# A change to a kernel

A Trainium2 kernel in Tile. Each change is traced through the code before it is run; then its result is given, and at the end why.

## The inputs

From the reference program:

~~~python
kernel_name = 'mk_conv_attn_hybrid_d2_conv_nchw256_c1d509'
~~~

The reference program's inputs, by name, type and shape:

~~~text
x: float32 [8, 256, 32, 32]
L0_conv_wq: float32 [4, 64, 64]
L0_conv_wk: float32 [4, 64, 64]
L0_conv_wv: float32 [4, 64, 64]
L0_conv_w_off_dw: float32 [64, 1, 6, 6]
L0_conv_b_off_dw: float32 [64]
L0_conv_w_off_pw: float32 [2, 64]
L0_conv_cpb_w1: float32 [64, 2]
L0_conv_cpb_b1: float32 [64]
L0_conv_cpb_w2: float32 [64, 64]
L0_conv_cpb_b2: float32 [64]
L0_conv_cpb_w3: float32 [1, 64]
L0_conv_cpb_b3: float32 [1]
L0_conv_w_out: float32 [256, 256]
L0_conv_b_out: float32 [256]
L1_attn_q_weight: float32 [256, 256]
L1_ffn_router_w: float32 [8, 256]
L1_ffn_w1: float32 [8, 256, 256]
L1_ffn_b1: float32 [8, 256]
L1_ffn_w2: float32 [8, 256, 256]
L1_ffn_b2: float32 [8, 256]
~~~

## The kernel

This version passes the check below. Parts that the changes do not touch are left out, as marked.

~~~python
from contextlib import ExitStack
import numpy as np
import concourse.bass as bass
import concourse.tile as tile
from concourse import mybir
from concourse._compat import with_exitstack
F32 = mybir.dt.float32
I32 = mybir.dt.int32
AF = mybir.ActivationFunctionType
ALU = mybir.AluOpType
AX = mybir.AxisListType
PSUM = bass.MemoryType.PSUM
P = 128
C = 256
H = W = 32
N = H * W
NJ = 64
KS = 6
E = 8
Q = 256
EPS = 1e-5
LARGE, SMALL = 256, 128
def tiles_of(slots):
    return (2 * N + E * (slots - 1)) // slots
TILES = tiles_of(SMALL) + 1
ROWS = max(tiles_of(LARGE) * LARGE, TILES * SMALL)
_PAR = [
    ("wq", 256), ("wk", 256), ("wv", 256), ("wo", 512), ("w2", 128), ("z3", 47),
    ("dw", 36), ("dwb", 1), ("pw", 4), ("w1x", 1), ("w1y", 1), ("cb1", 1), ("cb2", 1), ("cb3", 1),
    ("bo", 2), ("rw", 64),
]
_CST = [
    ("ident", 128), ("gavg", 128), ("base", 128), ("basef", 128),
    ("gq", 1), ("cx", 1), ("cy", 8), ("rev", 8),
    ("one", 1), ("before", 128), ("full", 8), ("upto", E * E), ("tiles", TILES), ("form", 12),
]
def _columns(spec):
    at, out = 0, {}
    for name, n in spec:
        out[name] = slice(at, at + n)
        at += n
    return out, at
PAR, NPAR = _columns(_PAR)
CST, NCST = _columns(_CST)
STEPS = 128
TURNS = STEPS // 2
def second_form(b, table, n):
    return n % 2 == 1
def in_order(tc, free):
    last, loose = {}, {}
    def after(ins, before):
        tc.add_manual_dep(
            ins, before.name,
            mybir.DependencyInfo(mybir.DependencyClass.NoSync, mybir.DependencyReason.DATA),
            reason="in order",
        )
    for ins in tc.nc.cur_bb.bb.instructions:
        before, others = last.get(ins.engine), loose.setdefault(ins.engine, [])
        if before is not None and (ins.name in free or not others):
            after(ins, before)
        if ins.name in free:
            others.append(ins)
        else:
            for other in others:
                after(ins, other)
            others.clear()
            last[ins.engine] = ins
@with_exitstack
def tile_conv_attn_hybrid(ctx: ExitStack, tc: tile.TileContext, x, par, qw, w1, w2_, cst, out):
    nc = tc.nc
    NB = x.shape[0]
    cpool = ctx.enter_context(tc.tile_pool(name="const", bufs=1))
    one = ctx.enter_context(tc.tile_pool(name="one", bufs=1))
    small = ctx.enter_context(tc.tile_pool(name="small", bufs=2))
    t8 = ctx.enter_context(tc.tile_pool(name="t8", bufs=7))
    t2 = ctx.enter_context(tc.tile_pool(name="t2", bufs=12))
    hpool = ctx.enter_context(tc.tile_pool(name="h", bufs=1))
    w1pool = ctx.enter_context(tc.tile_pool(name="w1", bufs=2))
    w2pool = ctx.enter_context(tc.tile_pool(name="w2", bufs=2))
    abpool = ctx.enter_context(tc.tile_pool(name="ab", bufs=2))
    dram = ctx.enter_context(tc.tile_pool(name="dram", bufs=3, space=bass.MemoryType.DRAM))
    ps_s = ctx.enter_context(tc.tile_pool(name="ps_s", bufs=1, space=PSUM))
    ps_h = ctx.enter_context(tc.tile_pool(name="ps_h", bufs=2, space=PSUM))
    ps_a = ctx.enter_context(tc.tile_pool(name="ps_a", bufs=1, space=PSUM))
    ps_m = ctx.enter_context(tc.tile_pool(name="ps_m", bufs=2, space=PSUM))
    def big(name):
        return t8.tile([P, 2, N], F32, tag="t8", name=name)
    def low(name, shape=(P, 2, Q)):
        return t2.tile(list(shape), F32, tag="t2", name=name)
    def psum(name):
        return ps_m.tile([P, 512], F32, tag="ps", name=name)
    def tokens(name):
        return big(name).rearrange("p a (m d) -> p (a m) d", d=C)
    still = ps_a.tile([P, 512], F32, tag="still", name="still")
# ... lines 95 to 99 left out
    def xin(b):
        return x[b].rearrange("(k p) h w -> p k (h w)", p=P)
    xb0 = big("xb")
    nc.sync.dma_start(out=xb0, in_=xin(0))
    cs = cpool.tile([P, NCST], F32, name="cs")
    nc.scalar.dma_start(out=cs, in_=cst)
    pr_ = cpool.tile([P, NPAR], F32, name="pr_")
    nc.scalar.dma_start(out=pr_, in_=par)
    qwt = cpool.tile([P, 2, C], F32, name="qwt")
    nc.sync.dma_start(out=qwt, in_=qw.rearrange("(k p) e -> p k e", p=P))
    def par_(name):
        return pr_[:, PAR[name]]
    def cst_(name):
        return cs[:, CST[name]]
    ident = cst_("ident")
    wq = par_("wq").rearrange("p (k o) -> p k o", k=2)
    wk = par_("wk").rearrange("p (k o) -> p k o", k=2)
    wv = par_("wv").rearrange("p (k o) -> p k o", k=2)
    wo = par_("wo").rearrange("p (k o) -> p k o", k=2)
    rw = par_("rw").rearrange("p (k e) -> p k e", k=2)
    base = cst_("base")
    rev = cst_("rev")
    pw = par_("pw")
    pwf = cpool.tile([P, 4, 32], F32, name="pwf")
    nc.vector.tensor_copy(pwf, pw.unsqueeze(2).to_broadcast([P, 4, 32]))
    frames = [cpool.tile([P, 36, 2, W + 2], F32, name=f"qp{n}") for n in range(2)]
    for qp in frames:
        nc.gpsimd.memset(qp, 0.0)
    c3s = [cpool.tile([P, 2, 2, 16], F32, name=f"c3{n}") for n in range(2)]
    for c3 in c3s:
        nc.gpsimd.memset(c3, 0.0)
    kvd = cpool.tile([P, 2, P], F32, name="kvd")
    nc.gpsimd.memset(kvd, 0.0)
    nw1y = cpool.tile([P, 1], F32, name="nw1y")
    nc.vector.tensor_scalar(nw1y, par_("w1y"), -1.0, None, ALU.mult)
    ncb2 = cpool.tile([P, 1], F32, name="ncb2")
    nc.vector.tensor_scalar(ncb2, par_("cb2"), -1.0, None, ALU.mult)
    lin_ = cpool.tile([P, 2], F32, name="lin_")
    lp = psum("lin")
    nc.tensor.matmul(lp[:, 0:1], lhsT=par_("w2"), rhs=par_("w1y"), start=True, stop=True)
    nc.vector.tensor_copy(lin_[:, 0:1], lp[:, 0:1])
    nc.vector.tensor_copy(lin_[:, 1:2], par_("cb2"))
    lp = psum("lin")
    nc.tensor.matmul(
        lp[:, 0:2], lhsT=par_("z3")[:, 15:16].to_broadcast([P, P]), rhs=lin_, start=True, stop=True
    )
    lin = cpool.tile([P, 2, 12], F32, name="lin")
    nc.vector.tensor_scalar(lin[:, 0], cst_("form"), lp[:, 0:1], None, ALU.mult)
    nc.vector.tensor_scalar(lin[:, 1], cst_("form"), lp[:, 1:2], par_("cb3"), ALU.mult, ALU.add)
    def inside(qp, k, h):
        return qp.rearrange("p (f r) k x -> p r f k x", f=4)[:, 4 * h : 4 * h + 4, :, k, 1 : W + 1]
    def halves(h):
        return slice(h * 512, (h + 1) * 512)
    def quarter(q):
        return slice(q * Q, (q + 1) * Q)
    def run(steps):
        for _ in steps:
            pass
    xss = [nc.dram_tensor(f"xs{n}", [ROWS, C], F32, kind="Internal").ap() for n in range(2)]
    power = cpool.tile([P, 8], F32, name="power")
    nc.vector.memset(power, -0.5)
    sents = set()
    zero = low("zero", (P, C))
    nc.vector.memset(zero, 0.0)
    run0, run1, run2 = (cpool.tile([P, 14, E], F32, name=f"run{n}") for n in range(3))
    for r in (run0, run1, run2):
        nc.vector.memset(r, 0.0)
    chosen = run0[:, 5:14]
    ends = cpool.tile([P, 9], F32, name="ends")
    nc.vector.memset(ends, 0.0)
    def prep(b, xb, st):
        qp = frames[b % 2]
        stats = small.tile([P, 2, 2, 6], F32, name="stats")
        mv = small.tile([P, 2, 2], F32, name="mv")
        gmean, dm = tiny[3][:, 0:2], tiny[3][:, 2:4]
        for k in range(2):
            for h in range(2):
                nc.vector.bn_stats(stats[:, k, h, :], xb[:, k, halves(h)])
            nc.vector.bn_aggr(mv[:, k, :], stats[:, k, :, :].rearrange("p h s -> p (h s)"))
            yield
        gm = psum("gm")
        nc.tensor.matmul(gm[:, 0:2], lhsT=cst_("gavg"), rhs=mv[:, :, 0], start=True, stop=True)
        nc.vector.tensor_copy(gmean, gm[:, 0:2])
        nc.vector.tensor_sub(dm, mv[:, :, 0], gm[:, 0:2])
        away = small.tile([P, 2], F32, name="away")
        nc.vector.tensor_sub(away, mv[:, :, 0], gm[:, 0:2])
        nc.vector.tensor_mul(dm, dm, away)
        nc.vector.tensor_add(mv[:, :, 1], dm, mv[:, :, 1])
        yield
        gv = psum("gv")
        nc.tensor.matmul(gv[:, 0:2], lhsT=cst_("gavg"), rhs=mv[:, :, 1], start=True, stop=True)
        grs = small.tile([P, 2], F32, name="grs")
        nc.vector.tensor_scalar(grs, gv[:, 0:2], EPS, None, ALU.add)
        yield
        nc.gpsimd.tensor_tensor(grs, grs, power[:, 0:2], ALU.pow)
        yield
        xn = xb
        for k in range(2):
            nc.vector.tensor_scalar(
                xn[:, k, :], xb[:, k, :], gmean[:, k : k + 1], grs[:, k : k + 1], ALU.subtract, ALU.mult
            )
            yield
        for k in range(2):
            for h in range(2):
                qs = psum("qs")
                nc.tensor.matmul(qs, lhsT=wq[:, k, :], rhs=xn[:, k, halves(h)], start=True, stop=True)
                nc.scalar.copy(inside(qp, k, h), qs.rearrange("p (r f x) -> p r f x", f=4, x=W))
            yield
        nonlocal convolving
        convolving = True
        oc = shared[:, 0:128].rearrange("p (y x) -> p y x", x=8)
        dw = par_("dw")
        for t in range(KS * KS):
            ky, kx = divmod(t, KS)
            row = (26, 0, 9, 18, 27, 1)[ky]
            tap = qp[:, row : row + 8].rearrange("p r k x -> p (r k) x")[:, :, kx : kx + 29 : 4]
            if t == 0:
                nc.vector.tensor_scalar(oc, tap, dw[:, 0:1], par_("dwb"), ALU.mult, ALU.add)
            else:
                nc.vector.scalar_tensor_tensor(oc, tap, dw[:, t : t + 1], oc, ALU.mult, ALU.add)
            if t % 3 == 2:
                yield
        oa = one.tile([P, 2, 8, 8], F32, name="oa")
        nc.scalar.activation(oa.rearrange("p k y x -> p y k x"), oc.rearrange("p (y k) x -> p y k x", k=2), AF.Gelu)
        convolving = False
        yield
        op = psum("op")
        for g in range(2):
            for c in range(2):
                nc.tensor.matmul(
                    op.rearrange("p (c k g y x) -> p c k g y x", c=2, k=2, g=2, x=8)[:, c, :, g, :, :],
                    lhsT=pw[:, 2 * g + c : 2 * g + c + 1].to_broadcast([P, P]), rhs=oa, start=True, stop=True,
                )
        opf = psum("opf")
        nc.tensor.matmul(
            opf[:, 0:128].rearrange("p (k y x) -> p k y x", k=2, x=8),
            lhsT=pwf.rearrange("p a x -> p (a x)"), rhs=oa, start=True, stop=True,
        )
        gk = one.tile([P, 640], F32, name="gk")
        nc.scalar.activation(gk[:, 0:512], op, AF.Tanh)
        nc.scalar.activation(gk[:, 512:640], opf[:, 0:128], AF.Tanh)
        yield
        for c in range(2):
            gc = gk[:, c * 256 : (c + 1) * 256].rearrange("p (n j) -> p n j", j=NJ)
            nc.vector.scalar_tensor_tensor(
                gc, gc, 4.0, base[:, c * NJ : (c + 1) * NJ].unsqueeze(1).to_broadcast([P, 4, NJ]), ALU.mult, ALU.add
            )
        nc.vector.scalar_tensor_tensor(gk[:, 512:640], gk[:, 512:640], 4.0, cst_("basef"), ALU.mult, ALU.add)
        nc.vector.tensor_scalar(gk, gk, 2.0 / 7.0, -1.0, ALU.mult, ALU.add)
        ft = one.tile([P, 2 * NJ], F32, name="ft")
        nc.vector.tensor_scalar(ft, gk[:, 512:640], -1.0, cst_("gq"), ALU.mult, ALU.add)
        yield
        fl = gk[:, 512:640]
        nc.scalar.activation(fl, ft, AF.Abs)
        nc.scalar.activation(fl, fl, AF.Ln, bias=1.0)
        yield
        nc.vector.tensor_scalar(ft, ft, 0.0, 2.0, ALU.is_ge, ALU.mult)
        nc.vector.scalar_tensor_tensor(ft, ft, -1.0, fl, ALU.add, ALU.mult)
        yield
        fp = psum("fp")
        nc.tensor.transpose(fp[:, 0:128], ft, ident)
        fr = ft.rearrange("p (c f) -> p c f", c=2)
        fpv = fp[:, 0:128].rearrange("p (g c x) -> p c g x", g=2, c=2)
        nc.vector.tensor_copy(fr[:, 0].rearrange("p (g x) -> p g x", g=2), fpv[:, 0])
        nc.vector.tensor_copy(
            fr[:, 1].rearrange("p (h g y) -> p h g y", h=2, g=2),
            fpv[:, 1].rearrange("p g (h y) -> p h g y", h=2),
        )
        fd = dram.tile([2, NJ, P], F32, name="fd")
        nc.sync.dma_start(out=fd.rearrange("k j f -> (k j) f"), in_=fr.rearrange("p c f -> p (c f)"))
        st["fd"] = fd
        c3 = c3s[b % 2]
        fdv = fd.rearrange("k (m q) (x h g y) -> q g m k h x y", q=4, x=2, h=2, g=2)
        for q in (2, 3):
            for g in range(2):
                r0 = 32 * q + 16 * g
                for k in range(2):
                    nc.sync.dma_start(out=c3[r0 : r0 + 16, k], in_=fdv[q, g, :, k, :, 1, :])
        yield
        nc.vector.tensor_scalar(gk[:, 0:512], gk[:, 0:512], 1.0, 16.0, ALU.add, ALU.mult)
        yield
        hx = gk[:, 0:256]
        nc.scalar.activation(hx, gk[:, 0:256], AF.Abs, bias=cst_("cx"))
        nc.scalar.activation(hx, hx, AF.Relu, bias=1.0, scale=-1.0)
        wt = big("wt")
        wt = wt.rearrange("p a (t f) -> p (a t) f", f=256)
        xt = big("xt")
        xt = xt.rearrange("p a (t k c) -> p (a t) k c", k=2, c=P)
        cy = cst_("cy")
        yield
        for t in range(0, 10, 2):
            if t:
                w2_ = wt[:, t - 2 : t, :]
                nc.gpsimd.tensor_tensor(w2_, w2_, hx.unsqueeze(1).to_broadcast([P, 2, 256]), ALU.mult)
            if t < 8:
                tp = psum("tp")
                tpv = tp.rearrange("p (t k c) -> p t k c", k=2, c=P)
                for u in range(2):
                    for k in range(2):
                        nc.tensor.transpose(tpv[:, u, k, :], xn[:, k, (t + u) * P : (t + u + 1) * P], ident)
                nc.scalar.copy(xt[:, t : t + 2], tpv)
                for u in (t, t + 1):
                    nc.scalar.activation(wt[:, u, :], gk[:, 256:512], AF.Abs, bias=cy[:, u : u + 1])
                w2_ = wt[:, t : t + 2, :]
                nc.scalar.activation(w2_, w2_, AF.Relu, bias=1.0, scale=-1.0)
            yield
        st["sampled"] = True
        kv = psum("kv") if b else ps_h.tile([P, 2, 512], F32, tag="h2p", name="h2p")[:, 0, :]
        for k in range(2):
            for t in range(8):
                nc.tensor.matmul(
                    kv[:, k * P : (k + 1) * P], lhsT=xt[:, t, k, :], rhs=wt[:, t, k * P : (k + 1) * P],
                    start=(t == 0), stop=(t == 7),
                )
        if b == 0:
            yield
        for g in range(2):
            d = slice(g * 64, (g + 1) * 64)
            nc.vector.tensor_copy(
                kvd[d].rearrange("p k (q g m) -> p k q g m", q=4, g=2)[:, :, :, g, :],
                kv[d, 0:256].rearrange("p (k j) -> p k j", k=2)[:, :, d].rearrange("p k (m q) -> p k q m", q=4),
            )
        yield
        kp = psum("kp")
        for k in range(2):
            nc.tensor.matmul(kp[:, k * P : (k + 1) * P], lhsT=wk[:, k, :], rhs=kvd[:, k, :], start=True, stop=True)
        for k in range(2):
            nc.tensor.matmul(
                kp[:, (2 + k) * P : (3 + k) * P], lhsT=kvd[:, k, :], rhs=wv[:, k, :], start=True, stop=True
            )
        kd = small.tile([P, 2, P], F32, name="kd")
        nc.vector.tensor_scalar(kd, kp[:, 0:256].rearrange("p (k j) -> p k j", k=2), 0.125, None, ALU.mult)
        vt = small.tile([P, 2, P], F32, name="vt")
        nc.vector.tensor_copy(vt, kp[:, 256:512].rearrange("p (k j) -> p k j", k=2))
        for kh in range(4):
            ch = c3[:, kh // 2, kh % 2]
            f = 4 * min(b, 2) + kh
            nc.vector.tensor_scalar(ch, ch, lin[:, 0, f : f + 1], lin[:, 1, f : f + 1], ALU.mult, ALU.add)
        st.update(kd=kd, vt=vt, qp=qp, c3=c3)
        yield
    def terms(b, k, h, part):
        number = 4 * k + 2 * h + part
        fd = sts[b]["fd"].rearrange("k (s r) f -> k r s f", r=2)
        ta = abpool.tile([P, 16, 2, 32], F32, name="ta")
        nb = abpool.tile([P, 16, 2, 16], F32, name="nb")
        nc_ = abpool.tile([P, 2, 8, 16], F32, name="nc")
        taf = ta.rearrange("p s g x -> p s (g x)")
        nbf = nb.rearrange("p s g y -> p s (g y)")
        ss = slice(part * 16, (part + 1) * 16)
        for r in range(2):
            rs = slice(64 * r, 64 * r + 64)
            nc.sync.dma_start(out=taf[rs], in_=fd[k, r, ss, 0:64].partition_broadcast(64))
            nc.sync.dma_start(out=nbf[rs], in_=fd[k, r, ss, 64 + 32 * h : 96 + 32 * h].partition_broadcast(64))
        def scale():
            nc.scalar.activation(taf, taf, AF.Identity, bias=par_("cb1"), scale=par_("w1x"))
            nc.scalar.activation(nbf, nbf, AF.Identity, scale=nw1y)
        def second():
            cps = [psum("cp") for _ in range(2)]
            for r, g in ((0, 0), (1, 1), (0, 1), (1, 0)):
                rs, gs = slice(64 * r, 64 * r + 64), slice(64 * g, 64 * g + 64)
                nc.tensor.matmul(
                    cps[r][gs, 0:128], lhsT=par_("w2")[rs, gs], rhs=nb[rs, 1::2, g, :],
                    start=True, stop=True, tile_position=(64 * r, 64 * g),
                )
            for r in range(2):
                nc.scalar.activation(
                    nc_[:, r].rearrange("p s y -> p (s y)"), cps[r][:, 0:128], AF.Identity, bias=ncb2,
                )
        def hold(half):
            nc.scalar.copy(held_nb[:, 4 * half : 4 * half + 4], nb[:, 8 * half + 1 : 8 * half + 8 : 2])
        return (ta, nb, nc_, b, number), scale, second, hold
    def first_layer(terms_, n):
        ta, nb, nc_, of, number = terms_
        h1 = hpool.tile([P, 2, 16, W], F32, name="h1", bufs=6)
        a = ta[:, n].unsqueeze(2).to_broadcast([P, 2, 16, W])
        b = nb[:, n].unsqueeze(3).to_broadcast([P, 2, 16, W])
        if second_form(of, number, n):
            b = held_nb[:, n // 2].unsqueeze(3).to_broadcast([P, 2, 16, W])
            nc.vector.tensor_tensor(h1, a, b, ALU.max)
            return h1, nc_[:, :, n // 2]
        nc.gpsimd.tensor_tensor(h1, a, b, ALU.subtract)
        return h1, None
    def rectify(h1, nc_):
        if nc_ is None:
            nc.scalar.activation(h1, h1, AF.Relu)
    def second_layer(h1, nc_):
        h2p = ps_h.tile([P, 2, 512], F32, tag="h2p", name="h2p")
        for r, g in ((0, 0), (1, 1), (0, 1), (1, 0)):
            rs, gs = slice(64 * r, 64 * r + 64), slice(64 * g, 64 * g + 64)
            nc.tensor.matmul(
                h2p[gs, r, :], lhsT=par_("w2")[rs, gs], rhs=h1[rs, g].rearrange("p y x -> p (y x)"),
                start=True, stop=True, tile_position=(64 * r, 64 * g),
            )
        h2 = hpool.tile([P, 2, 512], F32, name="h2", bufs=6)
        if nc_ is None:
            nc.scalar.activation(h2, h2p, AF.Relu, bias=par_("cb2"))
            return h2
        nc.vector.tensor_tensor(
            h2.rearrange("p r (y x) -> p r y x", x=W), h2p.rearrange("p r (y x) -> p r y x", x=W),
            nc_.unsqueeze(3).to_broadcast([P, 2, 16, W]), ALU.max,
        )
        return h2
    def third_layer(st, k, h, part, h2s):
        if part == 0:
            st["sim"] = ps_s.tile([P, 512], F32, tag="sim", name="sim")
            nc.tensor.matmul(
                st["sim"].rearrange("p (r f x) -> p r f x", f=4, x=W), lhsT=st["kd"][:, k, :], rhs=inside(st["qp"], k, h),
                start=True, stop=False,
            )
        sim = st["sim"]
        for u in range(2):
            m = 2 * part + u
            for q in range(4):
                nc.tensor.matmul(
                    sim[32 * q : 32 * q + 32, :], lhsT=par_("z3")[:, 15 - m : 47 - m],
                    rhs=h2s[2 * u + q // 2][:, q % 2, :],
                    start=False, stop=(m == 15), tile_position=(0, 32 * q),
                )
        if part < 7:
            return None
        ss = low("ss", (P, 512))
        nc.vector.tensor_tensor(
            ss.rearrange("p (y x) -> p y x", x=W), sim.rearrange("p (y x) -> p y x", x=W),
            st["c3"][:, k, h, :].unsqueeze(2).to_broadcast([P, 16, W]), ALU.add,
        )
        return ss
    def softmax(st, k, h, ss, o, bank):
        ex = low("ex", (P, 4, 128))
        def each_head(src, op, name):
            part = small.tile([P, 32], F32, name=name + "p")
            nc.vector.tensor_reduce(part, src.rearrange("p c (j m) -> p (c j) m", m=16), AX.X, op)
            head = small.tile([P, 8], F32, name=name)
            nc.vector.tensor_reduce(
                head.rearrange("p (c g) -> p c g", g=2),
                part.rearrange("p (c q g) -> p c g q", q=4, g=2), AX.X, op,
            )
            return head
        def combine(src, head, op):
            for c in range(4):
                nc.vector.tensor_tensor(
                    ex[:, c].rearrange("p (q g m) -> p q g m", q=4, g=2),
                    src[:, c].rearrange("p (q g m) -> p q g m", q=4, g=2),
                    head[:, 2 * c : 2 * c + 2].unsqueeze(1).unsqueeze(3).to_broadcast([P, 4, 2, 16]), op,
                )
        def turn(src, name):
            tp = bank(name)
            for i in range(4):
                nc.tensor.transpose(tp[:, i * P : (i + 1) * P], src[:, i * P : (i + 1) * P], ident)
            return tp
# ... lines 449 to 457 left out
        at = low("at", (P, 512))
# ... lines 459 to 464 left out
    def statistics(src, mv):
        s6 = small.tile([P, 6], F32, name="ls6")
        nc.vector.bn_stats(s6, src)
        nc.vector.bn_aggr(mv, s6)
    def factors(mv, n):
        rs = small.tile([P, n], F32, name="lrs")
        nc.vector.tensor_scalar(rs, mv[:, :, 1], EPS, None, ALU.add)
        sh = small.tile([P, n], F32, name="lsh")
        nc.vector.tensor_scalar(sh, mv[:, :, 0], -1.0, None, ALU.mult)
        yield
        nc.gpsimd.tensor_tensor(rs, rs, power[:, 0:n], ALU.pow)
        nc.gpsimd.tensor_tensor(sh, sh, rs, ALU.mult)
        yield
        return rs, sh
    def normalize(src, dst, m0, by):
        rs, sh = by
        for m in range(rs.shape[1]):
            nc.scalar.activation(
                dst[:, m0 + m, :], src[:, m0 + m, :], AF.Identity, bias=sh[:, m : m + 1], scale=rs[:, m : m + 1]
            )
    def attention(b, st, o, rt):
        x = xres.pop(b)
        x1, tt, tn, qt = None, None, None, None
        def residual_bias(h):
            for k in range(2):
                xh = x[:, k, halves(h)]
                nc.scalar.activation(xh, xh, AF.Identity, bias=par_("bo")[:, k : k + 1])
        def to_query(h):
            nonlocal x1, tt, tn, qt
            if h == 0:
                x1 = tokens("x1")
            for pair in (2 * h, 2 * h + 1):
                wp = psum("wp").rearrange("p (u c) -> p u c", u=2)
                for u in range(2):
                    ts = slice((2 * pair + u) * P, (2 * pair + u + 1) * P)
                    for k in range(2):
                        nc.tensor.matmul(
                            wp[:, u, k * P : (k + 1) * P], lhsT=x[:, k, ts], rhs=ident, is_transpose=True,
                            start=(u == 0 and k == 0), stop=False, skip_group_check=True,
                        )
                    for k in range(2):
# ... lines 506 to 523 left out
            for k in range(2):
                tp = psum("bp")
                for m in range(4):
                    nc.tensor.transpose(
# ... lines 528 to 533 left out
            for e in range(2):
                qs = psum("q1")
                for k in range(2):
                    nc.tensor.matmul(
# ... lines 538 to 543 left out
        xu = dram.tile([N, C], F32, name="xu")
        uns = []
        def finish(q):
# ... lines 547 to 551 left out
            yield
            tp = psum("bp").rearrange("p (k i) -> p k i", k=2)
            for k in range(2):
                for u in range(2):
# ... lines 556 to 565 left out
            if q % 2:
                lq = psum("lq")
                for k in range(2):
                    for p_ in (q - 1, q):
# ... lines 570 to 577 left out
        def others():
            for f in list(finishing):
                if next(f, f) is f:
                    finishing.remove(f)
        def slots(todo, last):
            sgs = []
            for n in range(len(todo) + 1):
                if n < len(todo):
                    q, mp = todo[n]
                    ap = psum("ap").rearrange("p (u i) -> p u i", u=2)
                    for u in range(2):
                        m0 = (2 * mp + u) * P
                        for k in range(2):
# ... lines 591 to 593 left out
                            )
                if n and n % 2 == 0:
                    q = todo[n - 1][0]
                    vp = psum("vp").rearrange("p (i c) -> p i c", i=2)
                    for s in range(2):
                        for u in range(2):
# ... lines 600 to 606 left out
                if n < len(todo):
                    sg = low("sg")
                    nc.scalar.activation(sg, ap, AF.Sigmoid)
                    sgs.append(sg)
                if n and n % 2 == 0:
                    xs = x1[:, 2 * q : 2 * q + 2, :]
                    nc.vector.tensor_tensor(xs, xs, vp, ALU.add)
                    if last and (n == len(todo) or todo[n][0] != q):
                        finishing.append(finish(q))
                yield
        def upper():
            nonlocal attending
            residual_bias(0)
            yield
            yield from to_query(0)
            attending = True
            yield from slots([(q, mp) for q in range(2) for mp in range(2)], False)
            attending = False
        def rest():
            nonlocal attending, sorting, ut, lqs
            for n, _ in enumerate(softmax(st, 1, 1, st["last"], o, psum)):
                if n == 1:
                    residual_bias(1)
# ... lines 630 to 633 left out
            attending = True
            for n, _ in enumerate(slots([(q, mp) for q in range(4) for mp in range(2 if q < 2 else 0, 4)], True)):
                if n % 3 == 0:
                    yield
# ... lines 638 to 644 left out
            attending = sorting = True
            steps = route(lqs, rt, LARGE if b == NB - 1 else SMALL)
            for _ in range(5):
                while b < NB - 1 and turn % 2 == 0:
                    yield
                next(steps)
# ... lines 651 to 669 left out
    def route(lqs, rt, slots_):
        def wide(a):
            return a.unsqueeze(2).to_broadcast([P, 8, E])
        def held(name, shape, dtype=F32):
            return small.tile(list(shape), dtype, name=name)
        revv = rev.unsqueeze(1).to_broadcast([P, 8, E])
        assert not convolving
        def part(n):
            return shared[:, 64 * n : 64 * n + 64].rearrange("p (m e) -> p m e", e=E)
        def few(n, size=8):
            return shared[:, 192 + n : 192 + n + size]
        bank = psum("lp")
        for c in range(2):
            nc.tensor.transpose(bank[:, c * P : (c + 1) * P], lqs[:, c * P : (c + 1) * P], ident)
        lg = part(0)
        nc.vector.tensor_copy(
            lg.rearrange("p (q c) e -> p q c e", c=2),
            bank[:, 0:Q].rearrange("p (c q e) -> p q c e", c=2, q=4)[:, :, :, 0:E],
        )
        def pick(name):
            m = one.tile([P, 8], F32, name="m" + name)
            nc.vector.tensor_reduce(m, lg, AX.X, ALU.max)
            eq, first = part(1), few(0)
            nc.vector.tensor_tensor(eq, lg, wide(m), ALU.is_equal)
            nc.vector.tensor_tensor(eq, eq, revv, ALU.mult)
            nc.vector.tensor_reduce(first, eq, AX.X, ALU.max)
            oh = one.tile([P, 8, E], F32, name="oh" + name)
            nc.vector.tensor_tensor(oh, wide(first), revv, ALU.is_equal)
            return m, oh
# ... lines 699 to 707 left out
        sums = one.tile([P, 9, E], F32, name="sums")
        nc.vector.tensor_tensor(run1[:, 4:13], run0[:, 4:13], run0[:, 3:12], ALU.add)
        nc.vector.tensor_tensor(run2[:, 4:13], run1[:, 4:13], run1[:, 2:11], ALU.add)
        nc.vector.tensor_tensor(sums, run2[:, 4:13], run2[:, 0:9], ALU.add)
        yield
        cnt = psum("cnt")[:, 0:72].rearrange("p (m e) -> p m e", e=E)
        nc.tensor.matmul(cnt, lhsT=cst_("before"), rhs=chosen, start=True, stop=False, skip_group_check=True)
        nc.tensor.matmul(cnt, lhsT=cst_("one").to_broadcast([P, P]), rhs=sums, start=False, stop=True, skip_group_check=True)
        most = N // slots_
        need = shared[:, 64 : 64 + 8 * most].rearrange("p (e n) -> p e n", e=E)
# ... lines 718 to 723 left out
        nc.vector.tensor_tensor(
            part(1), many.unsqueeze(1).to_broadcast([P, E, E]), cst_("upto").rearrange("p (e f) -> p e f", e=E), ALU.mult
        )
        nc.vector.tensor_reduce(ends[:, 1:9], part(1), AX.X, ALU.add)
        at = part(2)
        nc.vector.scalar_tensor_tensor(
            at, ends[:, 0:8].unsqueeze(1).to_broadcast([P, 8, E]), float(slots_), cnt[:, 0:8, :], ALU.mult, ALU.add
# ... lines 731 to 735 left out
        for c, oh in enumerate((oh1, oh2)):
            nc.vector.tensor_tensor(part(1), at, oh, ALU.mult)
            nc.vector.tensor_reduce(place[c], part(1), AX.X, ALU.add)
        slot = held("slot", (P, 2, 8), I32)
        for c in range(2):
# ... lines 741 to 746 left out
            cst_("tiles").unsqueeze(2).to_broadcast([P, TILES, E - 1]), ALU.is_le,
# ... lines 748 to 753 left out
    def experts(b, rt):
        xs = rt["xs"]
        slots_ = LARGE if b == NB - 1 else SMALL
        several = LARGE // slots_
        rounds = -(-tiles_of(slots_) // several)
        yv = dram.tile([rounds * LARGE, C], F32, name=f"ys{slots_}")
        rows, tokens_, first, second = {}, {}, {}, {}
        def at(t):
            return slice(t * LARGE, (t + 1) * LARGE)
        def fetch(t):
            rows[t] = low("xl")
            nc.sync.dma_start(out=rows[t], in_=xs[at(t), :].rearrange("(s p) c -> p s c", p=P))
        def weights(t, pool, width, w, name):
            f = pool.tile([P, 2, width], F32, name=name)
            for u in range(several):
                n = t * several + u
                e = nc.sync.value_load(rt["expert"][0:1, n : n + 1], min_val=0, max_val=E - 1)
                nc.sync.dma_start(out=f[:, u, :], in_=w[bass.ds(e, 1)].rearrange("e p c -> (e p) c"))
            return f
# ... lines 773 to 776 left out
        for n in range(rounds + 2):
            if n >= 2:
                f2, ht = second.pop(n - 2), tokens_.pop(n - 2)
                yp = psum("yp").rearrange("p (s c) -> p s c", s=2)
                for s in range(2):
                    for f in range(2):
# ... lines 783 to 794 left out
            if n < rounds:
                second[n] = weights(n, w2pool, 3 * C, w2_, "w2")
            if 1 <= n <= rounds:
                f1, xg = first.pop(n - 1), tokens_[n - 1]
                hp = psum("hp").rearrange("p (f i) -> p f i", f=2)
                for f in range(2):
                    for u in range(several):
# ... lines 802 to 808 left out
                for f in range(2):
                    for u in range(several):
                        us = slice(u * slots_, (u + 1) * slots_)
                        nc.scalar.activation(
                            ht[:, f, us], hp[:, f, us], AF.Gelu, bias=f1[:, u, 2 * C + f : 2 * C + f + 1]
                        )
            if n + 1 < rounds:
                first[n + 1] = weights(n + 1, w1pool, 2 * C + 2, w1, "w1")
            yield
            if n < rounds:
                xl = rows.pop(n)
                tp = psum("tp").rearrange("p (k i) -> p k i", k=2)
                for k in range(2):
                    for s in range(2):
# ... lines 823 to 825 left out
            yield
        sums.append((b, combine(b, rt, yv)))
    def combine(b, rt, yv):
        xu, slot = rt["xu"], rt["slot"]
        got, xc = {}, {}
        for n in range(22):
            if n >= 8 and n % 4 == 0:
                xl = xc.pop(n // 4 - 2)
                tp = psum("op").rearrange("p (k i) -> p k i", k=2)
                for k in range(2):
                    for u in range(2):
# ... lines 837 to 846 left out
            if n < 16:
                m, c = divmod(n, 2)
                if n % 4 == 0:
                    xc[m // 2] = low("xc")
                    nc.sync.dma_start(out=xc[m // 2], in_=xu.rearrange("(m p) c -> p m c", p=P)[:, m : m + 2, :])
                if c == 0:
                    got[m] = low("gs")
                nc.gpsimd.indirect_dma_start(
                    out=got[m][:, c, :], out_offset=None, in_=yv[:, :],
                    in_offset=bass.IndirectOffsetOnAxis(ap=slot[:, c, m : m + 1], axis=0),
                )
            yield
    class Side:
        def __init__(self, prep_steps):
            self.prep, self.waiting, self.busy, self.left = prep_steps, [], True, True
        def step(self, both=True):
            busy = False
            if self.waiting and not (sorting and self.busy):
                busy = self.busy
                self.busy = next(self.waiting[0], None)
                if self.busy is None:
                    self.waiting.pop(0)
                    self.busy = True
            if self.left and both and not busy:
                self.left = next(self.prep, self) is not self
        def finish(self):
            while self.left or self.waiting:
                self.step()
    sts, os_, xres = [{} for _ in range(NB)], {}, {}
    first = prep(0, xb0, sts[0])
    while "fd" not in sts[0]:
        next(first)
    total = NB * STEPS
    table, scale, second, hold = terms(0, 0, 0, 0)
    while "sampled" not in sts[0]:
        next(first)
    scale()
    second()
    for half in range(2):
        hold(half)
    h1s = [first_layer(table, n) for n in range(4)]
    for h in h1s:
        rectify(*h)
    run(first)
    h2s, side = [], None
    mains, mixtures, sums = [], [], []
    def place(t):
        b, s = divmod(t, STEPS)
        return b, s // 64, s // 32 % 2
    def logits(t):
        b, k, h = place(t)
        ss = third_layer(sts[b], k, h, t // 4 % 8, h2s[:4])
        del h2s[:4]
        if ss is None:
            return None
        if (k, h) == (0, 0):
            os_[b] = big("o")
        if (k, h) == (1, 1):
            sts[b]["last"] = ss
        else:
            return softmax(sts[b], k, h, ss, os_[b], psum)
    def residual(b):
        xres[b] = big("x")
        nc.sync.dma_start(out=xres[b], in_=xin(b))
    def advance(what):
        for steps in list(what):
            if next(steps[1], what) is what:
                what.remove(steps)
    def mix(b, i, part):
        of = mixtures[0][0] if mixtures else NB
        if b == NB - 1 and of >= b - 2:
            if part and (i >= TURNS - 2 if of == b - 1 else i > 9 and (i % 2 or i % 3 == 0)):
                whole()
        elif of == b - 2:
            if not part:
                due = i in ODD
            else:
                due = i == 26 or i in ODD or i - 1 in ODD
            if due:
                step(mixtures)
        elif of == b - 3 and i == 9 and not part:
            step(mixtures)
    ODD = (31, 33, 35, 37, 39, 41, 43, 45, 47, 49, 51, 53, 55)
    def step(what):
        if what and next(what[0][1], what) is what:
            what.pop(0)
    def whole():
        of = mixtures[0][0] if mixtures else NB
        for _ in range(3):
            if mixtures and mixtures[0][0] == of:
                step(mixtures)
    for n in range(NB * TURNS):
        b, i = divmod(n, TURNS)
        turn = i
        if i == 0:
            steps = iter(())
            if b + 1 < NB:
                xb = big("xb")
                nc.sync.dma_start(out=xb, in_=xin(b + 1))
                steps = prep(b + 1, xb, sts[b + 1])
            side = Side(steps)
        if b == 0 and i in (8, 16):
            nc.sync.dma_start(
                out=xss[i // 8 - 1].rearrange("(t p) c -> p t c", p=P),
                in_=zero.unsqueeze(1).to_broadcast([P, ROWS // P, C]),
            )
        if i == 46:
            residual(b)
        coming_ = (n // 8 + 1) * 16
        if coming_ < total and n % 8 == 0:
            b_, k_, h_ = place(coming_)
            coming, scale, second, hold = terms(b_, k_, h_, coming_ // 16 % 2)
        if n % 8 == 6 and coming_ < total:
            table = coming
        mix(b, i, 0)
        new = []
        if n + 2 < NB * TURNS:
            new = [first_layer(table, (2 * n + 4 + r) % 16) for r in range(2)]
        h1s += new
        h2s += [second_layer(*h1s.pop(0)) for _ in range(2)]
        for h in new:
            rectify(*h)
        ready = n % 2 == 0 and n and logits(2 * n - 1)
        if coming_ < total:
            if n % 8 == 3:
                scale()
            elif n % 8 == 4:
                second()
                hold(0)
            elif n % 8 == 6:
                hold(1)
        if i > 4 and not (sorting and i % 2):
            side.step(i > (8 if b else 4))
        if ready:
            side.waiting.append(ready)
        if i == 0 and b:
            mains.append((b, below))
        elif i == 53:
            above, below = attention(b, sts[b], os_.pop(b), {})
            mains.append((b, above))
        advance(mains)
        mix(b, i, 1)
        step(sums)
        if i == TURNS - 1:
            side.finish()
    logits(total - 1)
    mains.append((b, below))
    n = sorted_ = 0
    while mains:
        advance(mains)
        if sorted_ or not attending and n % 2:
            whole()
        sorted_ = sorted_ or sorting
        n += 1
    while mixtures:
        whole()
        step(sums)
    while sums:
        step(sums)
    in_order(tc, sents)
def _blocks(mats):
    a = np.zeros((P, len(mats) // 2, P), np.float32)
    for n, m in enumerate(mats):
        k, g = divmod(n, 2)
        a[g * 64 : (g + 1) * 64, k, g * 64 : (g + 1) * 64] = m
    return a.reshape(P, -1)
def _params(i):
    def twice(a):
        a = np.asarray(a).reshape(64, -1)
        return np.concatenate([a, a], 0)
    wide = np.zeros((P, 47), np.float32)
    pw = np.zeros((P, 2, 2), np.float32)
    for g in range(2):
        wide[g * 64 : (g + 1) * 64, 15 + 16 * g] = i["L0_conv_cpb_w3"][0]
        pw[g * 64 : (g + 1) * 64, g, :] = i["L0_conv_w_off_pw"].T
    w2 = i["L0_conv_cpb_w2"].T
    router = np.zeros((C, 32), np.float32)
    router[:, :E] = i["L1_ffn_router_w"].T
    cols = {
        "wq": _blocks([m.T for m in i["L0_conv_wq"]]),
        "wk": _blocks([m.T for m in i["L0_conv_wk"]]),
        "wv": _blocks([m.T for m in i["L0_conv_wv"]]),
        "wo": i["L0_conv_w_out"].T.reshape(2, P, C).transpose(1, 0, 2).reshape(P, 2 * C),
        "w2": _blocks([w2, w2]),
        "z3": wide,
        "dw": twice(i["L0_conv_w_off_dw"]),
        "dwb": twice(i["L0_conv_b_off_dw"]),
        "pw": pw.reshape(P, 4),
        "w1x": twice(i["L0_conv_cpb_w1"][:, 0]),
        "w1y": twice(i["L0_conv_cpb_w1"][:, 1]),
        "cb1": twice(i["L0_conv_cpb_b1"]),
        "cb2": twice(i["L0_conv_cpb_b2"]),
        "cb3": np.broadcast_to(i["L0_conv_cpb_b3"].reshape(1, 1), (P, 1)),
        "bo": i["L0_conv_b_out"].reshape(2, P).T,
        "rw": router.reshape(2, P, 32).transpose(1, 0, 2).reshape(P, 64),
    }
    return np.concatenate([cols[n] for n, _ in _PAR], 1)
def _constants():
    p = np.arange(P)
    j = np.arange(NJ)
    grid = np.stack([j % 8, j // 8])
    cols = {
        "ident": np.eye(P),
        "gavg": (p[:, None] // 8 == p[None, :] // 8) / 8.0,
        "base": np.broadcast_to(grid.reshape(1, 128), (P, 128)),
        "basef": np.tile(grid[(p // 32) % 2], (1, 2)),
        "gq": (2.0 * (p % 32) / 31.0 - 1.0)[:, None],
        "cx": (-0.5 - p % 32)[:, None],
        "cy": -0.5 - (4 * np.arange(8)[None, :] + p[:, None] // 32),
        "rev": np.broadcast_to(E - np.arange(E)[None, :], (P, E)),
        "one": np.ones((P, 1)),
        "before": p[:, None] < p[None, :],
        "full": np.broadcast_to(SMALL * np.arange(8.0)[None, :], (P, 8)),
        "upto": np.broadcast_to((np.arange(E)[None, :] <= np.arange(E)[:, None]).reshape(1, E * E), (P, E * E)),
        "tiles": np.broadcast_to(np.arange(TILES)[None, :], (P, TILES)),
        "form": np.array(
            [
                [second_form(b, 2 * kh + s // 16, s % 16) for b in range(3) for kh in range(4)]
                for s in 2 * (p % 16) + p // 64
            ]
        ),
    }
    return np.concatenate([cols[n].astype(np.float32) for n, _ in _CST], 1)
def arrays_of(inputs):
    i = {k: np.asarray(v) for k, v in inputs.items()}
    def rows(a):
        return a.reshape(E, 2, P, C).transpose(0, 2, 1, 3).reshape(E, P, 2 * C)
    b1 = i["L1_ffn_b1"].reshape(E, 2, P).transpose(0, 2, 1)
    return {
        "in_x": i["x"], "in_par": _params(i), "in_qw": i["L1_attn_q_weight"],
        "in_w1": np.concatenate([rows(i["L1_ffn_w1"]), b1], 2),
        "in_w2": np.concatenate([rows(i["L1_ffn_w2"]), np.broadcast_to(i["L1_ffn_b2"][:, None], (E, P, C))], 2),
        "in_cst": _constants(),
    }
def kernel(**inputs):
# ... lines 1082 to 1085 left out
    args = [
        nc.dram_tensor(name, a.shape, mybir.dt.from_np(a.dtype), kind="ExternalInput").ap()
        for name, a in arrays.items()
    ]
    out = nc.dram_tensor("out_x", arrays["in_x"].shape, F32, kind="ExternalOutput").ap()
# ... lines 1091 to 1095 left out
~~~

## The check

Each version is built for the chip and then run in the instruction-level simulator with its race detector on. The run must end, and the outputs must be finite and agree with the reference within bounds. A version can fail by a data race, a semaphore race, a deadlock, NaN or inf, wrong values, a read of memory that it has not written, or a refusal by the build. The simulator fills memory that was never written with NaN and refuses most reads of bytes that still belong to an earlier tile. Tile gives a tile its slot at its first write; tiles of one tag take their slots in the order in which the code first writes them, while other ready work may be reordered; a deadlock over slots is found when the kernel is built.

## Change 1, to the kernel above

~~~diff
--- before.py
+++ after.py
@@ -217,7 +217,7 @@
                 nc.vector.tensor_scalar(oc, tap, dw[:, 0:1], par_("dwb"), ALU.mult, ALU.add)
             else:
                 nc.vector.scalar_tensor_tensor(oc, tap, dw[:, t : t + 1], oc, ALU.mult, ALU.add)
-            if t % 3 == 2:
+            if t % 4 == 3:
                 yield
         oa = one.tile([P, 2, 8, 8], F32, name="oa")
         nc.scalar.activation(oa.rearrange("p k y x -> p y k x"), oc.rearrange("p (y k) x -> p y k x", k=2), AF.Gelu)
@@ -354,17 +354,14 @@
             nc.scalar.activation(taf, taf, AF.Identity, bias=par_("cb1"), scale=par_("w1x"))
             nc.scalar.activation(nbf, nbf, AF.Identity, scale=nw1y)
         def second():
-            cps = [psum("cp") for _ in range(2)]
+            cp = psum("cp").rearrange("p (r s) -> p r s", r=2)
             for r, g in ((0, 0), (1, 1), (0, 1), (1, 0)):
                 rs, gs = slice(64 * r, 64 * r + 64), slice(64 * g, 64 * g + 64)
                 nc.tensor.matmul(
-                    cps[r][gs, 0:128], lhsT=par_("w2")[rs, gs], rhs=nb[rs, 1::2, g, :],
+                    cp[gs, r, 0:128], lhsT=par_("w2")[rs, gs], rhs=nb[rs, 1::2, g, :],
                     start=True, stop=True, tile_position=(64 * r, 64 * g),
                 )
-            for r in range(2):
-                nc.scalar.activation(
-                    nc_[:, r].rearrange("p s y -> p (s y)"), cps[r][:, 0:128], AF.Identity, bias=ncb2,
-                )
+            nc.scalar.activation(nc_.rearrange("p r s y -> p r (s y)"), cp[:, :, 0:128], AF.Identity, bias=ncb2)
         def hold(half):
             nc.scalar.copy(held_nb[:, 4 * half : 4 * half + 4], nb[:, 8 * half + 1 : 8 * half + 8 : 2])
         return (ta, nb, nc_, b, number), scale, second, hold
@@ -914,19 +911,14 @@
                 what.remove(steps)
     def mix(b, i, part):
         of = mixtures[0][0] if mixtures else NB
-        if b == NB - 1 and of >= b - 2:
-            if part and (i >= TURNS - 2 if of == b - 1 else i > 9 and (i % 2 or i % 3 == 0)):
-                whole()
-        elif of == b - 2:
-            if not part:
-                due = i in ODD
-            else:
-                due = i == 26 or i in ODD or i - 1 in ODD
-            if due:
+        odd, first_, last = (LATE, 2, 1) if b == NB - 1 else (ODD, 26, 9)
+        if of == b - 2:
+            if i in odd or part and (i == first_ or i - 1 in odd) or b == NB - 1 and i == odd[-1] + 2 and not part:
                 step(mixtures)
-        elif of == b - 3 and i == 9 and not part:
+        elif of == b - 3 and i == last and not part:
             step(mixtures)
     ODD = (31, 33, 35, 37, 39, 41, 43, 45, 47, 49, 51, 53, 55)
+    LATE = (3, 7, 35, 37, 39, 41, 43, 45, 47, 49, 51, 53, 55)
     def step(what):
         if what and next(what[0][1], what) is what:
             what.pop(0)
@@ -972,11 +964,12 @@
                 scale()
             elif n % 8 == 4:
                 second()
+            elif n % 8 == 5:
                 hold(0)
             elif n % 8 == 6:
                 hold(1)
         if i > 4 and not (sorting and i % 2):
-            side.step(i > (8 if b else 4))
+            side.step(i > (8 if b else 4) and not (i > 44 and i % 8 in (3, 4)))
         if ready:
             side.waiting.append(ready)
         if i == 0 and b:
@@ -997,6 +990,7 @@
         if sorted_ or not attending and n % 2:
             whole()
         sorted_ = sorted_ or sorting
+        step(sums)
         n += 1
     while mixtures:
         whole()
~~~

### Trace

1. The diff, in order:
   - `prep`: the tap loop yields at `t % 4 == 3` instead of `t % 3 == 2`. It touches `oc` in `shared` and the flag `convolving`.
   - `second()`: two `psum("cp")` tiles become one, viewed as `[P, 2, 256]`. The four matmuls write `cp[gs, r, 0:128]`, and two activations become one over both r. It touches tag `ps` (2 slots) and `nc_`.
   - `mix`: new schedule with `LATE` for the last image; the `whole()` branch goes. It changes the issue order of `experts`.
   - Turn loop: `hold(0)` moves from `n % 8 == 4` to 5. It touches `held_nb[:, 0:4]`.
   - `side.step`: prep is skipped at i > 44 with i % 8 in (3, 4).
   - Tail: `step(sums)` is added to the `while mains` loop.

2. Tap loop. t runs 0..35. The old code yielded at 2, 5, ..., 35, which is 12 times; the new one yields at 3, 7, ..., 35, which is 9 times. The last tap still yields before `oa` is written. The arithmetic on `oc` keeps its order on VectorE. Does `assert not convolving` in `route` become reachable? The convolution starts after the same number of prep yields as before. The new skip acts only past turn 44, and the flag falls three prep steps sooner, so a start of `route` that used to fall after the convolution is not overtaken from this side.

3. `second()`, shapes. `psum("cp")` is `[P, 512]` F32, 2048 bytes per partition, exactly one bank. `"p (r s) -> p r s"` with r=2 gives s=256. r=0 is bytes 0..511 and r=1 is bytes 1024..1535 of that same bank. The activation reads `cp[:, :, 0:128]`, `[P, 2, 128]`, and writes `nc_` as `p r (s y)`, 2 x 128. The shapes agree, ScalarE may read PSUM, and the output is in SBUF. All values read have been written: r=0 and r=1 each get partitions 0..63 (g=0) and 64..127 (g=1).

4. `second()`, written bits. Each matmul has `start=True, stop=True`. A start clears the bits over the bank in the quadrants written, never the data, and no later matmul accumulates into this tile. The values from r=0 therefore survive the start of r=1. Arithmetic alone would come out right.

5. `second()`, the order of the four matmuls:
   - M1: (r,g)=(0,0), `tile_position=(0,0)`, array rows 0..63, output partitions 0..63, bytes 0..511.
   - M2: (1,1), position (64,64), rows 64..127, output partitions 64..127, bytes 1024..1535.
   - M3: (0,1), position (0,64), rows 0..63, output partitions 64..127, bytes 0..511.
   - M4: (1,0), position (64,0), rows 64..127, output partitions 0..63, bytes 1024..1535.

   Before the change, r chose the tile: M1 and M3 wrote `cps[0]`, M2 and M4 wrote `cps[1]`, which are two live tiles in different banks. Now every one writes the same bank.

6. Is anything ordering M2 against M3, or M1 against M4? The four sit back to back on the TensorE queue. M2 and M3 use different row groups and different array tiles, which the Trainium skill (TensorE, packing small matmuls) says run concurrently, with starts about 4 ns apart. Their outputs share partitions 64..127, hence quadrants 2 and 3, of one bank. The PSUM page states that different row tiles may not access the same bank at the same time, that this is left to software, and that two such writes into one bank x quadrant raise `PSUM_COLLISION`, measured at 4 or more fp32 columns. Here there are 128 columns.

7. Could the tile framework supply the missing order? Two TensorE instructions in one bank get queue order only, with no wait between them, and row tiles are the named exception to that being enough. The byte ranges are disjoint. `in_order` adds `NoSync` edges, which fix issue order and emit no wait. Program-order completion of matmuls does not stop their writes from overlapping in time. The collision stays open.

8. Comparison with the other tiled groups. `second_layer` writes `h2p[gs, r, :]`, where `[P, 2, 512]` puts r=0 and r=1 in separate banks. `third_layer` uses `tile_position=(0, 32 * q)`, one row position and four column tiles in disjoint quadrants. Neither puts two row positions into one bank; only the new `cp` does. It is met the first time at the setup call `second()` before the main loop, then once every eight turns.

9. `hold(0)`. `first_layer` uses index `(2n+4+r) % 16`: at n%8=4 it takes 12, 13; at 5 it takes 14, 15; at 6 it takes 0, 1 of the new table. The odd ones read `held_nb` 6, 7, then 0. `hold(0)` at n%8=5 writes 0..3 after the `first_layer` call of that turn, and index 0 is first read one turn later. `hold(1)` writes 4..7 at n%8=6, and index 4 (n=9) is next read at n%8=2. `nb` is written before, and its next buffer is requested at n%8=0. Correct data in each case.

10. `mix`. `LATE` and `ODD` are bound before the first call of `mix`, so the closure finds them. For the ordinary image: part 0 gives 13 steps, part 1 gives 1+13+13=27, total 40, plus one at i=9, as before. For the last image: part 0 gives 13+1 (i=57)=14, part 1 gives 1 (i=2)+13+13=27, total 41, plus i=1 for a mixture of b-3 if one remains. The totals match 41. The number of yields in `experts` is partly left out. The mixture of the image before last now waits for the tail, where `whole()` drains it.

11. Tail `step(sums)`. `combine` takes `low` tiles among the 12 of `t2`, now beside `slots` and `softmax`. `got` and `xc` are held over several steps. Whether that can close a slot cycle depends on lines of `combine`, `rest` and `experts` that are left out; nothing printed shows one. The side skip merely delays prep, and `side.finish()` at i=63 completes it.

12. Weighing. The slot schedule in step 11 is a possible, unproven fault. Steps 5 to 8 show a fault on printed lines in the first call of `second()`: two row tiles write the same bank and quadrants with no wait between them. The values would otherwise be right, so the expected first report is the PSUM bank conflict. The residual doubt is whether the detector sees two writes of one engine as concurrent.

Verdict before the run: it fails with a data race (chance of passing: 17 in 100).

### Result

The version failed with a data race.

~~~text
PsumBankConflict: PSUM bank conflict (core 0): PE WRITE(cp_321) and the earlier PE WRITE(cp_321) both use PSUM bank 7, partitions 64-95, and nothing orders them: the earlier instruction is PE instruction #48 and engine PE is only synchronized with PE instructions through #30. PSUM collision: two Tensor Engine matmuls from different row tiles (stationary operands at SBUF partitions 64 and 0, tiling mode 64x64) write the same PSUM bank quadrant (partitions 64-127 and 64-127) without ordering. The PE array runs different row tiles of one tiling mode concurrently; on trn2 this is NRT error 1004 (PSUM_COLLISION) at 4 or more fp32 columns per matmul and silently wrong sums at 1-2 columns.
Prior Instruction I-323 :  PE Matmult wait:S[DMAHW0_49]>=48 out=[dt.float32@cp_321_set+33024:[[512, 64], [1, 128]]] in=[dt.float32@nb_251_set+32816:[[512, 64], [64, 8], [1, 16]], dt.float32@pr__101_set+101632:[[1567, 64], [1, 64]]] start_tensor_calc=True stop_tensor_calc=True tile_size=(64, 64) tile_position=(64, 64) 
Current Instruction I-324 :  PE Matmult out=[dt.float32@cp_321_set+32768:[[512, 64], [1, 128]]] in=[dt.float32@nb_251_set+48:[[512, 64], [64, 8], [1, 16]], dt.float32@pr__101_set+1344:[[1567, 64], [1, 64]]] start_tensor_calc=True stop_tensor_calc=True tile_size=(64, 64) tile_position=(0, 64) 
~~~

## Trying a fix

Steps 5 to 7 found it: I-323 is M2 at (64, 64), I-324 is M3 at (0, 64), both writing `cp_321` in bank 7, partitions 64-95. A repair must give each r its own bank; an `h2p` tile does, keeping the single activation.

~~~diff
--- before.py
+++ after.py
@@ -355,5 +355,5 @@
             nc.scalar.activation(nbf, nbf, AF.Identity, scale=nw1y)
         def second():
-            cp = psum("cp").rearrange("p (r s) -> p r s", r=2)
+            cp = ps_h.tile([P, 2, 512], F32, tag="h2p", name="cp")
             for r, g in ((0, 0), (1, 1), (0, 1), (1, 0)):
                 rs, gs = slice(64 * r, 64 * r + 64), slice(64 * g, 64 * g + 64)
~~~

Row r=0 now writes one bank and r=1 the other, as in `second_layer`; within a bank one row tile writes disjoint quadrants. No bank is added. At setup `kv` holds one `h2p` slot and `cp` takes the second, which its activation frees before `second_layer` needs it, so no slot cycle appears. The new `mix` schedule and the tail's `step(sums)` rest partly on left-out lines and remain the main doubt. Chance of passing: 84 in 100.

The patched version passed the check.

The run confirms the build, the values and the race check; the patched version was not run on a chip. The patch cures the fault and keeps the single activation; `cp` now shares the two `h2p` slots with `second_layer`. "A repair must give each r its own bank" is too strong: a real wait between the row tiles would also serve. No hunk was tested alone.

## Why change 1 failed

The rule is the Trainium skill's (PSUM, bank collisions): software must keep different row tiles from writing one bank and quadrant at the same time, and disjoint columns do not help. Before the change, the two live tiles of `cps`, one for each r, kept the row tiles in different banks. A chip would be exposed to the same collision: with 128 columns per matmul, error 1004 is to be expected.

The trace in hindsight. The forecast before the first run was right. Steps 5 to 7 decided it, and they hold. Step 12's doubt, whether the detector sees "two writes of one engine as concurrent", is settled: it does where the two matmuls come from different row tiles of one tiling mode.

Step 11, and step 10's count of yields in `experts`, rested on left-out lines. The patched version keeps the new `mix`, the tail `step(sums)`, the prep skip and the later `hold(0)`, and it passes, so with `cp` on `h2p` no slot cycle occurs under the check.

To carry over. When a change merges the PSUM tiles of row-tiled matmuls, list each matmul's row position, output partitions and bank. Two different row positions of one tiling mode writing the same bank and quadrant need an ordering stronger than the TensorE queue, even where their columns are disjoint.
